# A change to a kernel

A Trainium2 kernel in Tile for eight cores. Each change is traced through the code before it is run; then its result is given, and at the end why.

## The inputs

From the reference program:

~~~python
kernel_name = 'mk_vit_tower_postln_d1_tok_img768_r4_c92eb0'
~~~

The reference program's inputs, by name, type and shape, before any split over the cores:

~~~text
x: bfloat16 [128, 3, 64, 64]
L0_tok_W: bfloat16 [768, 192]
L0_attn_w_q: bfloat16 [192, 768]
L0_attn_w_k: bfloat16 [192, 768]
L0_attn_w_v: bfloat16 [192, 768]
L0_attn_w_o: bfloat16 [768, 192]
L0_attn_b_o: bfloat16 [192]
L0_ffn_gate_w: bfloat16 [192, 16]
L0_ffn_gate_b: bfloat16 [16]
L0_ffn_fc1_w: bfloat16 [16, 192, 384]
L0_ffn_fc1_b: bfloat16 [16, 384]
L0_ffn_ln_w: bfloat16 [16, 384]
L0_ffn_ln_b: bfloat16 [16, 384]
L0_ffn_fc2_w: bfloat16 [16, 384, 192]
L0_ffn_fc2_b: bfloat16 [16, 192]
~~~

## The kernel

This version passes the check below.

~~~python
import concourse.bass as bass
import concourse.tile as tile
from concourse import mybir
from concourse.masks import make_identity
from concourse.libnrt import PhysicalAddress, get_dma_mask_from_physical, logical_to_physical_core_id
from concourse.kernels.custom_comms.operand import DstId, remote_transfer
BF = mybir.dt.bfloat16
F32 = mybir.dt.float32
ACT = mybir.ActivationFunctionType
OP = mybir.AluOpType
AX = mybir.AxisListType
EPS = 1e-5
ORDER = [0, 1] + list(range(6, 16)) + [2, 3, 4, 5]
NCOEF = 12
NE = 16
def input_shard_spec():
    return {"x": (("core_a", "core_b", "hbm"), None, None, None)}
def kernel(tc, ins, outs):
    nc = tc.nc
    ins = {k: v[tuple(slice(None) for _ in v.shape)] for k, v in ins.items()}
    x = ins["x"]
    out = outs[0][:, :, :]
    with (
        tc.sbuf_pool(name="sb", bufs=1) as sb,
        tc.psum_pool(name="ps", bufs=1) as ps,
        tc.manual_schedule(engines={mybir.EngineType.PE, mybir.EngineType.Pool, mybir.EngineType.DVE, mybir.EngineType.Activation}),
    ):
        cnt = [0]
        def S(shape, dt=BF, name=None):
            cnt[0] += 1
            n = name or f"s{cnt[0]}"
            return sb.tile(shape, dt, name=n, tag=n)
        def P(bank, shape, dt=F32):
            cnt[0] += 1
            n = f"p{cnt[0]}"
            return ps.tile(shape, dt, name=n, tag=n, offset=bank * 2048)
        x_sb = S([128, 3, 512], name="x_sb")
        W_sb = S([128, 2, 3, 192], name="W_sb")
        wq_sb = S([96, 2, 768], name="wq_sb")
        wk_sb = S([96, 2, 768], name="wk_sb")
        wv_sb = S([96, 2, 768], name="wv_sb")
        wo_sb = S([128, 6, 192], name="wo_sb")
        gw_sb = S([97, 2, NE], name="gw_sb")
        fc1_sb = S([97, 2, NE, 384], name="fc1_sb")
        fc2_sb = S([128, NE, 3, 192], name="fc2_sb")
        ln_sb = S([32, 384], name="ln_sb")
        bo_sb = S([128, 192], name="bo_sb")
        fb_sb = S([128, 192], name="fb_sb")
        cs_sb = S([128, 192], name="cs_sb")
        ident = S([128, 128], name="ident")
        xv = x.rearrange("b c (z p) w -> c b z (p w)", p=8)
        nc.sync.dma_start(out=x_sb[:, 0], in_=xv[0])
        nc.gpsimd.dma_start(out=x_sb[:, 1], in_=xv[1])
        nc.sync.dma_start(out=x_sb[:, 2], in_=xv[2])
        make_identity(nc, ident[:])
        nc.sync.dma_start(out=W_sb[:], in_=ins["L0_tok_W"].rearrange("(u q c) e -> q u c e", u=2, c=3))
        for t, n in ((wq_sb, "q"), (wk_sb, "k"), (wv_sb, "v")):
            nc.sync.dma_start(out=t[:], in_=ins["L0_attn_w_" + n].rearrange("(j p) n -> p j n", j=2))
        nc.gpsimd.dma_start(out=ln_sb[0:16], in_=ins["L0_ffn_ln_w"])
        nc.gpsimd.dma_start(out=ln_sb[16:32], in_=ins["L0_ffn_ln_b"])
        nc.vector.memset(bo_sb[:], 0.0)
        nc.vector.memset(fb_sb[:], 0.0)
        nc.gpsimd.dma_start(out=bo_sb[0:1], in_=ins["L0_attn_b_o"].unsqueeze(0))
        f2v = ins["L0_ffn_fc2_w"].rearrange("e (p k) d -> p e k d", k=3)
        f1v = ins["L0_ffn_fc1_w"].rearrange("e (j p) h -> p j e h", j=2)
        def load2(c):
            es = slice(c * 4, c * 4 + 4)
            nc.sync.dma_start(out=fc2_sb[:, es], in_=f2v[:, es])
        def load1(c):
            es = slice(c * 4, c * 4 + 4)
            for j in range(2):
                nc.sync.dma_start(out=fc1_sb[0:96, j, es], in_=f1v[:, j, es])
        load2(0)
        nc.sync.dma_start(out=wo_sb[:], in_=ins["L0_attn_w_o"].rearrange("(k p) n -> p k n", p=128))
        load2(1)
        load1(0)
        load2(2)
        load2(3)
        load1(1)
        load1(2)
        load1(3)
        warm = S([128, 512], name="warm")
        actw = S([128, 1], name="actw")
        mA = S([128, 128], name="mA")
        mB = S([128, 192], name="mB")
        nc.vector.memset(warm[:], 0.0)
        nc.scalar.activation(out=actw[:], in_=warm[:, 0:1], func=ACT.Exp)
        nc.gpsimd.dma_start(out=gw_sb[0:96], in_=ins["L0_ffn_gate_w"].rearrange("(j p) n -> p j n", j=2))
        nc.gpsimd.dma_start(out=gw_sb[96:97, 1], in_=ins["L0_ffn_gate_b"].unsqueeze(0))
        nc.gpsimd.dma_start(out=fb_sb[0:16], in_=ins["L0_ffn_fc2_b"])
        nc.gpsimd.dma_start(out=fc1_sb[96:97, 1], in_=ins["L0_ffn_fc1_b"].unsqueeze(0))
        nc.vector.memset(mA[:], 0.0)
        nc.vector.memset(mB[:], 0.0)
        mAv = mA[:].rearrange("p (a h c) -> p a h c", h=2, c=16)
        mBv = mB[:].rearrange("p (a h c) -> p a h c", h=2, c=16)
        nc.vector.memset(mAv[0:1, :, 0], 1.0)
        nc.vector.memset(mAv[32:33, :, 1], 1.0)
        nc.vector.memset(mBv[0:1, :, 1], -1e30)
        nc.vector.memset(mBv[32:33, :, 0], -1e30)
        mhalf = S([128, 2], F32, name="mhalf")
        nc.gpsimd.memset(mhalf[:], -0.5)
        onesq = S([128, 128], name="onesq")
        nc.gpsimd.memset(onesq[:], 1.0)
        lnZ = S([128, 3, 520], name="lnZ")
        nc.vector.memset(lnZ[:], 0.0)
        w2p = S([128, NE, 3, 194], name="w2p")
        nc.gpsimd.memset(w2p[:, :, :, 192:193], 1.0)
        h1T = S([97, 2, 256], name="h1T")
        nc.gpsimd.memset(h1T[96:97, :, :], 1.0)
        ge = S([128, 2, 20], F32, name="ge")
        g3 = S([128, 2, 8], F32, name="g3")
        comb = S([128, 2, NE], F32, name="comb")
        coef = S([128, 2, 128], name="coef")
        for i in range(5):
            nc.gpsimd.memset(ge[:, :, 15 + i:16 + i], -1.0 - i)
            nc.gpsimd.memset(g3[:, :, 3 + i:4 + i], -1.0 - i)
        nc.gpsimd.memset(comb[:, :, 0:1], 1.0)
        nc.gpsimd.memset(coef[:], 0.0)
        epst = S([128, 1], F32, name="epst")
        nc.gpsimd.memset(epst[:], EPS)
        every = S([128, 8, 384], name="every")
        sel = S([128, 128], name="sel")
        nc.vector.memset(sel[:], 0.0)
        nident = S([128, 128], name="nident")
        def sel_copy():
          nc.vector.tensor_scalar_mul(out=nident[:], in0=ident[:], scalar1=-1.0)
          nc.vector.tensor_copy(
            out=sel[0:16].rearrange("p (g s) -> p s g", s=32)[:, 8:12],
            in_=ident[0:16, 0:16].rearrange("p (i g) -> p i g", g=4),
        )
        def evac(i, out, in_):
            (nc.vector.tensor_copy if i % 2 == 0 else nc.scalar.copy)(out=out, in_=in_)
        def warmup(n, bank):
            pw = P(bank, [128, 512])
            for _ in range(n):
                nc.tensor.matmul(pw[:], warm[:, 0:128], warm[:], start=True, stop=True)
        warmup(5, 7)
        p_h0T = [P(6 + j, [96, 256]) for j in range(2)]
        p_sc = [P(4, [128, 2, 512]), P(6, [128, 2, 512])]
        def mask(hf):
            for i in range(2):
                nc.tensor.matmul(p_sc[hf][:, i, 0:192], mA[:], mB[:], start=True, stop=True)
        x2 = S([128, 3, 4, 128], name="x2")
        xT = S([128, 3, 2, 256], name="xT")
        def relayout(c):
            nc.vector.tensor_copy(
                out=x2[:, c].rearrange("k w (p v) -> k w p v", p=8),
                in_=x_sb[:, c, :].rearrange("k (p w v) -> k w p v", p=8, w=4),
            )
        def patch_t(c):
            for w2 in range(2):
                pt = P(2 * c + w2, [128, 2, 128], BF)
                for i in range(2):
                    nc.tensor.transpose(pt[:, i, :], x2[:, c, w2 * 2 + i], ident[:])
                evac(
                    w2,
                    xT[:, c].rearrange("q u (r w) -> q w r u", w=4)[:, w2 * 2:w2 * 2 + 2],
                    pt[:].rearrange("q w (r u) -> q w r u", u=2),
                )
        relayout(0)
        relayout(1)
        patch_t(0)
        relayout(2)
        patch_t(1)
        patch_t(2)
        sel_copy()
        nc.vector.memset(every[:, 0:4], 0.0)
        for c in range(3):
            for u in range(2):
                for j in range(2):
                    i = c * 2 + u
                    nc.tensor.matmul(
                        p_h0T[j][:], W_sb[:, u, c, j * 96:j * 96 + 96], xT[:, c, u], start=i == 0, stop=i == 5,
                        skip_group_check=True,
                    )
        h0T = S([96, 2, 256], name="h0T")
        for j in range(2):
            evac(j, h0T[:, j], p_h0T[j][:])
        nc.vector.memset(every[:, 4:8], 0.0)
        mask(0)
        p_ln = P(3, [128, 3, 32], BF)
        for k in range(3):
            nc.tensor.transpose(p_ln[:, k], ln_sb[:, k::3], ident[0:32, 0:32])
        lnT = S([128, 3, 16], F32, name="lnT")
        nc.scalar.copy(out=lnT[:], in_=p_ln[:, :, 0:16])
        lnZv = lnZ[:].rearrange("p k (i s) -> p k i s", s=130)[:, :, :, 0:128]
        lnZv = lnZv.rearrange("p k i (g q) -> p k i g q", q=32)
        for w in range(2):
            nc.scalar.copy(
                out=lnZv[:, :, :, :, w],
                in_=p_ln[:, :, w * 16:w * 16 + 16].rearrange("p k (i g) -> p k i g", g=4),
            )
        qk = S([128, 6, 2, 256], name="qk")
        def proj_qk(m, bank):
            pq = P(bank, [128, 2, 256])
            for i, w in enumerate((wq_sb, wk_sb)):
                for j in range(2):
                    nc.tensor.matmul(
                        pq[:, i], w[:, j, m * 128:m * 128 + 128], h0T[:, j], start=j == 0, stop=j == 1
                    )
            evac(0 if m in (1, 3) else 1, qk[:, m], pq[:])
        def scores(hf):
            for h in range(hf * 6, hf * 6 + 6):
                for t in range(2):
                    for g in range(4):
                        r = slice((h % 2) * 64, (h % 2) * 64 + 64)
                        cs = slice(t * 128 + g * 32, t * 128 + g * 32 + 32)
                        o = t * 96 + (h // 2 - hf * 3) * 32
                        nc.tensor.matmul(
                            p_sc[hf][g * 32:g * 32 + 32, h % 2, o:o + 32],
                            qk[r, h // 2, 0, cs], qk[r, h // 2, 1, cs],
                            start=False, stop=True, skip_group_check=True,
                        )
        mx = S([128, 2, 2, 6], name="mx")
        sm = S([128, 2, 2, 6], F32, name="sm")
        pe_ = S([128, 2, 2, 6, 32], name="pexp")
        pn = S([128, 2, 2, 6, 32], name="pnorm")
        pT = S([128, 2, 2, 6, 32], name="pT")
        def scv(hf):
            return p_sc[hf][:, :, 0:192].rearrange("p i (a k) -> p i a k", k=32)
        def sm_max(hf):
            nc.vector.tensor_reduce(out=mx[:, hf], in_=scv(hf), axis=AX.X, op=OP.max)
        def sm_sub(hf):
            for i in range(2):
                nc.tensor.matmul(
                    p_sc[hf][:, i, 0:192], nident[:], mx[:, hf, i].unsqueeze(2).to_broadcast([128, 6, 32]),
                    start=False, stop=True, skip_group_check=True,
                )
        def sm_exp(hf):
            nc.scalar.activation(out=pe_[:, hf], in_=scv(hf), func=ACT.Exp, scale=0.125)
        def sm_sum(hf):
            nc.vector.tensor_reduce(out=sm[:, hf], in_=pe_[:, hf], axis=AX.X, op=OP.add)
            nc.vector.reciprocal(out=sm[:, hf], in_=sm[:, hf])
        def sm_mul(hf, eng, ks=slice(0, 2)):
            eng.tensor_tensor(
                out=pn[:, hf, ks], in0=pe_[:, hf, ks],
                in1=sm[:, hf, ks].unsqueeze(3).to_broadcast([128, ks.stop - ks.start, 6, 32]), op=OP.mult,
            )
        def sm_t(hf):
            nc.vector.transpose(
                out=pT[:, hf].rearrange("p i a b -> p (i a b)"), in_=pn[:, hf].rearrange("p i a b -> p (i a b)")
            )
        v_sb = S([128, 2, 768], name="v_sb")
        def proj_v(t, hf, bank):
            pv = P(bank, [128, 384])
            for j in range(2):
                nc.tensor.matmul(
                    pv[:], h0T[:, j, t * 128:t * 128 + 128], wv_sb[:, j, hf * 384:hf * 384 + 384],
                    start=j == 0, stop=j == 1,
                )
            return t, hf, pv
        def keep_v(t, hf, pv):
            nc.scalar.copy(out=v_sb[:, t, hf * 384:hf * 384 + 384], in_=pv[:])
        def prep_w2(e, eng):
            if eng is nc.gpsimd:
                eng.tensor_tensor(
                    out=w2p[:, e, :, 0:192], in0=fc2_sb[:, e],
                    in1=lnT[:, :, e].unsqueeze(2).to_broadcast([128, 3, 192]), op=OP.mult,
                )
            else:
                for k in range(3):
                    eng.tensor_scalar_mul(out=w2p[:, e, k, 0:192], in0=fc2_sb[:, e, k], scalar1=lnT[:, k, e:e + 1])
        p_res = [P(2 + t, [128, 192]) for t in range(2)]
        def residual(t):
            nc.tensor.matmul(p_res[t][:], onesq[:], bo_sb[:], start=True, stop=False, skip_group_check=True)
            for i in range(6):
                c, u = divmod(i, 2)
                nc.tensor.matmul(
                    p_res[t][:], xT[:, c, u, t::2], W_sb[:, u, c, :], start=False, stop=False, skip_group_check=True
                )
        for m, bank in enumerate((0, 1, 2, 3, 0)):
            proj_qk(m, bank)
        for i, (w, bank) in enumerate(((wq_sb, 1), (wk_sb, 2))):
            pq = P(bank, [128, 256])
            for j in range(2):
                nc.tensor.matmul(pq[:], w[:, j, 640:768], h0T[:, j], start=j == 0, stop=j == 1)
            evac(1 - i, qk[:, 5, i], pq[:])
        scores(0)
        sm_max(0)
        mask(1)
        scores(1)
        sm_max(1)
        sm_sub(0)
        sm_exp(0)
        pv = [proj_v(0, 0, 0)]
        sm_sub(1)
        sm_exp(1)
        pv += [proj_v(1, 0, 1), proj_v(0, 1, 4), proj_v(1, 1, 5)]
        for p in pv:
            keep_v(*p)
        residual(0)
        residual(1)
        sm_sum(0)
        for e in (2, 3, 0):
            prep_w2(e, nc.gpsimd)
        sm_mul(0, nc.gpsimd)
        sm_sum(1)
        sm_mul(1, nc.gpsimd, slice(0, 1))
        sm_mul(1, nc.vector, slice(1, 2))
        sm_t(0)
        sm_t(1)
        nc.scalar.activation(out=actw[:], in_=epst[:], func=ACT.Sqrt)
        p_cs = P(7, [128, 192])
        def cs_rows(i):
            for k in range(3):
                for g in range(4):
                    e = 4 * i + g
                    nc.tensor.matmul(
                        p_cs[32 * g:32 * g + 32], lnZ[:, k, e * 32:e * 32 + 32], fc2_sb[:, e, k],
                        start=False, stop=i == 3 and k == 2, skip_group_check=True, tile_position=(0, 32 * g),
                    )
        mu = S([128, 4, 192], F32, name="mu")
        def centre(i):
            wc = w2p[:, ORDER[NCOEF + i], :, 0:192]
            nc.vector.scalar_tensor_tensor(
                out=wc, in0=mu[:, i].unsqueeze(1).to_broadcast([128, 3, 192]), scalar=-1.0 / 384, in1=wc,
                op0=OP.mult, op1=OP.add,
            )
        for e in (4, 5, 1, 6, 7, 8, 9, 10, 11, 12):
            prep_w2(e, nc.gpsimd)
        late = [(e, k) for e in (13, 14, 15) for k in range(3)]
        def prep_late():
            if late:
                e, k = late.pop(0)
                nc.gpsimd.tensor_tensor(
                    out=w2p[:, e, k, 0:192], in0=fc2_sb[:, e, k],
                    in1=lnT[:, k, e:e + 1].to_broadcast([128, 192]), op=OP.mult,
                )
        OT = S([128, 6, 2, 4, 32], name="OT")
        p_o = [P(b, [128, 6, 2, 32]) for b in (0, 1, 4, 5)]
        for hf in range(2):
            for h in range(hf * 6, hf * 6 + 6):
                for t in range(2):
                    for g in range(4):
                        pr = slice(g * 32, g * 32 + 32)
                        nc.tensor.matmul(
                            p_o[g][(h % 2) * 64:(h % 2) * 64 + 64, h // 2, t],
                            v_sb[pr, t, h * 64:h * 64 + 64], pT[pr, hf, h % 2, t * 3 + h // 2 - hf * 3],
                            start=True, stop=True, skip_group_check=True, tile_position=(g * 32, (h % 2) * 64),
                        )
        for g in range(4):
            evac(g, OT[:, :, :, g, :], p_o[g][:])
        nc.tensor.matmul(p_cs[:], sel[:], fb_sb[:], start=True, stop=False, skip_group_check=True)
        def sums(n, pm):
            for i in range(2):
                for k in range(3):
                    nc.tensor.matmul(
                        pm[:, i], onesq[:], w2p[:, ORDER[NCOEF + n * 2 + i], k, 0:192], start=k == 0, stop=k == 2
                    )
        def keep_sums(n, pm):
            nc.scalar.copy(out=mu[:, n * 2:n * 2 + 2], in_=pm[:])
        p_mu0 = P(6, [128, 2, 192])
        sums(0, p_mu0)
        keep_sums(0, p_mu0)
        cs_rows(0)
        for t in range(2):
            for k in range(6):
                nc.tensor.matmul(
                    p_res[t][:], OT[:, k].rearrange("p a g q -> p (a g q)")[:, t::2], wo_sb[:, k],
                    start=False, stop=k == 5, skip_group_check=True,
                )
        def norm_apply(out_, src, st):
            nc.vector.tensor_scalar(
                out=out_, in0=src, scalar1=st[0][:, 0:1], scalar2=st[1][:], op0=OP.subtract, op1=OP.mult
            )
        acc = [S([128, 192], F32, name=f"acc{t}") for t in range(2)]
        h1b = S([128, 2, 192], name="h1b")
        p_mu1 = P(4, [128, 2, 192])
        sums(1, p_mu1)
        cs_rows(1)
        st1 = [[S([128, n], F32, name=f"l1{n}_{t}") for n in (6, 2, 1)] for t in range(2)]
        def bn(t, src, st):
            nc.vector.bn_stats(out=st[0][:], in_=src)
        def rstd(st):
            nc.vector.bn_aggr(out=st[1][:], in_=st[0][:])
            nc.scalar.activation(out=st[2][:], in_=st[1][:, 1:2], func=ACT.Sqrt, bias=epst[:])
        def rec(st):
            nc.vector.reciprocal(out=st[2][:], in_=st[2][:])
        bn(0, p_res[0][:], st1[0])
        rstd(st1[0])
        bn(1, p_res[1][:], st1[1])
        rec(st1[0])
        rstd(st1[1])
        keep_sums(1, p_mu1)
        norm_apply(h1b[:, 0], p_res[0][:], st1[0][1:])
        rec(st1[1])
        norm_apply(h1b[:, 1], p_res[1][:], st1[1][1:])
        nc.scalar.activation(out=actw[:], in_=epst[:], func=ACT.Gelu)
        p_hT = [P(t, [96, 2, 128], BF) for t in range(2)]
        for t in range(2):
            for j in range(2):
                nc.tensor.transpose(p_hT[t][:, j], h1b[:, t, j * 96:j * 96 + 96], ident[:])
            nc.vector.tensor_copy(out=h1T[0:96, :, t * 128:t * 128 + 128], in_=p_hT[t][:])
            if t == 0:
                cs_rows(2)
        av = S([128, NE, 2], F32, name="av")
        combr = S([128, NE, 2], F32, name="combr")
        coefv = coef[:].rearrange("p t (g s) -> p t s g", s=32)
        def coefm(e):
            return coef[:, :, 32 * (e % 4) + 2 * (e // 4)]
        gts = {}
        hs = {}
        pgs = {}
        gbank = [0]
        def next_bank():
            gbank[0] += 1
            return (gbank[0] - 1) % 4
        def dve_sq(i):
            return i in (1, 5, 9, 14)
        def fc1(i):
            e = ORDER[i]
            ph = P(4 + (i % 2) * 2, [128, 3, 256])
            for k in range(3):
                for j in range(2):
                    K = 96 + j
                    nc.tensor.matmul(
                        ph[:, k], fc1_sb[0:K, j, e, k::3], h1T[0:K, j], start=j == 0, stop=j == 1
                    )
            hs[i] = ph
        def gelu(i):
            e = ORDER[i]
            ph = hs.pop(i)
            gt = sb.tile([128, 3, 256], BF, name="gt", tag="gt", bufs=4)
            for ks in ((slice(0, 2), slice(2, 3)) if i == 0 else (slice(0, 3),)):
                nc.scalar.activation(out=gt[:, ks], in_=ph[:, ks], func=ACT.Gelu)
            g2 = sb.tile([128, 3, 256], BF, name="g2", tag="g2", bufs=4)
            gts[e] = (gt, g2)
            if not dve_sq(i) and i < NE - 1:
                act_square(i)
        def act_square(i):
            gt, g2 = gts[ORDER[i]]
            nc.scalar.activation(out=g2[:], in_=gt[:], func=ACT.Square)
        def square(e):
            gt, g2 = gts[e]
            nc.vector.tensor_tensor(out=g2[:], in0=gt[:], in1=gt[:], op=OP.mult)
        def fc2(e):
            gt, g2 = gts[e]
            pgs[e] = P(next_bank(), [128, 2, 256])
            for t in range(2):
                for k in range(3):
                    nc.tensor.matmul(
                        pgs[e][:, t, 0:193], gt[:, k, t * 128:t * 128 + 128], w2p[:, e, k, 0:193],
                        start=k == 0, stop=k == 2, skip_group_check=True,
                    )
        def sumsq(e):
            gt, g2 = gts.pop(e)
            for t in range(2):
                for k in range(3):
                    nc.tensor.matmul(
                        pgs[e][:, t, 193:194], g2[:, k, t * 128:t * 128 + 128], onesq[:, 0:1],
                        start=k == 0, stop=k == 2, skip_group_check=True,
                    )
        sts = {}
        def stat(e, p=None):
            stat_a(e)
            if p is not None:
                scale(p)
            stat_b(e)
            if p is not None and p in ORDER[:NCOEF]:
                nc.vector.scalar_tensor_tensor(
                    out=coefm(p), in0=sts[p][0][:], scalar=-1.0 / 384, in1=av[:, p], op0=OP.mult, op1=OP.mult
                )
            stat_c(e)
        def stat_a(e):
            sts[e] = [sb.tile([128, 2], F32, name=n, tag=n, bufs=3) for n in ("sv", "rr", "w")]
            nc.vector.tensor_copy(out=sts[e][0][:], in_=pgs[e][:, :, 192])
        def stat_b(e):
            sv, rr, w = sts[e]
            nc.vector.scalar_tensor_tensor(
                out=w[:], in0=sv[:], scalar=-1.0 / 384, in1=sv[:], op0=OP.mult, op1=OP.mult
            )
        def stat_c(e):
            sv, rr, w = sts[e]
            nc.vector.scalar_tensor_tensor(
                out=w[:], in0=w[:], scalar=384 * EPS, in1=pgs[e][:, :, 193], op0=OP.add, op1=OP.add
            )
            nc.gpsimd.tensor_tensor(out=rr[:], in0=w[:], in1=mhalf[:], op=OP.pow)
            prep_late()
        def scale(p):
            nc.vector.tensor_tensor(out=av[:, p], in0=sts[p][1][:], in1=combr[:, p], op=OP.mult)
        def accum(p, ts=(0, 1)):
            for t in ts:
                nc.vector.scalar_tensor_tensor(
                    out=acc[t][:], in0=pgs[p][:, t, 0:192], scalar=av[:, p, t:t + 1], in1=acc[t][:],
                    op0=OP.mult, op1=OP.add,
                )
        p_g = P(6, [128, 2, NE])
        pgv = [p_g[:, t] for t in range(2)]
        for t in range(2):
            if t:
                cs_rows(3)
                nc.scalar.copy(out=cs_sb[:], in_=p_cs[:])
            for j in range(2):
                K = 96 + j
                nc.tensor.matmul(
                    pgv[t], h1T[0:K, j, t * 128:t * 128 + 128], gw_sb[0:K, j], start=j == 0, stop=j == 1
                )
        fc1(0)
        fc1(1)
        ngm = S([128, 2], F32, name="ngm")
        gs = S([128, 2], F32, name="gs")
        gd = S([128, 2, 15], F32, name="gd")
        gth = S([128, 2, 15], F32, name="gth")
        gdn = S([128, 2, 15], F32, name="gdn")
        g8 = S([128, 2, 8], F32, name="g8")
        gr = S([128, 2, 20], F32, name="gr")
        gsrc = p_g[:, :, 1:16]
        nc.vector.tensor_reduce(out=ngm[:], in_=gsrc, axis=AX.X, op=OP.max)
        nc.vector.tensor_tensor(
            out=gd[:], in0=gsrc, in1=ngm[:].unsqueeze(2).to_broadcast([128, 2, 15]), op=OP.subtract
        )
        nc.scalar.activation(out=gth[:], in_=gd[:], func=ACT.Tanh, scale=0.5)
        gelu(0)
        gelu(1)
        for t in range(2):
            norm_apply(acc[t][:], p_res[t][:], st1[t][1:])
        nc.vector.tensor_scalar(out=gdn[:], in0=gth[:], scalar1=-1.0, scalar2=1.0, op0=OP.mult, op1=OP.add)
        nc.vector.reciprocal(out=gdn[:], in_=gdn[:])
        nc.vector.scalar_tensor_tensor(
            out=ge[:, :, 0:15], in0=gth[:], scalar=1.0, in1=gdn[:], op0=OP.add, op1=OP.mult
        )
        nc.vector.tensor_reduce(out=gs[:], in_=ge[:, :, 0:15], axis=AX.X, op=OP.add)
        for t in range(2):
            nc.vector.max(out=g8[:, t], in_=ge[:, t, 0:15])
        nc.vector.tensor_copy(out=g3[:, :, 0:3], in_=g8[:, :, 0:3])
        for t in range(2):
            nc.vector.match_replace(out=gr[:, t], in_to_replace=g3[:, t], in_values=ge[:, t], imm_value=0.0)
        square(ORDER[1])
        nc.vector.tensor_tensor(out=gr[:], in0=ge[:], in1=gr[:], op=OP.subtract)
        nc.vector.reciprocal(out=gs[:], in_=gs[:])
        nc.vector.tensor_tensor(
            out=comb[:, :, 1:16], in0=gr[:, :, 0:15], in1=gs[:].unsqueeze(2).to_broadcast([128, 2, 15]), op=OP.mult
        )
        combT = comb[:].rearrange("p t e -> p e t")
        nc.vector.tensor_scalar_mul(out=combr[:], in0=combT, scalar1=384.0 ** 0.5)
        combv = comb[:].rearrange("p t (i g) -> p t i g", g=4)
        nc.vector.tensor_copy(out=coefv[:, :, 1:9:2], in_=combv)
        nc.vector.tensor_copy(out=coefv[:, :, 8:12], in_=combv)
        p_fT = P(4, [128, 2, 128], BF)
        cT = S([128, 2, 128], name="cT")
        p_f = P(5, [128, 2, 192])
        for i in range(NE - 2):
            e = ORDER[i]
            fc2(e)
            fc1(i + 2)
            if i + 2 == NE - 1:
                for t in range(2):
                    nc.tensor.transpose(p_fT[:, t], coef[:, t], ident[:])
            gelu(i + 2)
            sumsq(e)
            if dve_sq(i + 1) and i:
                square(ORDER[i + 1])
            if i + 2 == NE - 1:
                nc.vector.tensor_copy(out=cT[:], in_=p_fT[:])
            if i < NE - 3:
                stat(e, ORDER[i - 1] if i else None)
                if i:
                    accum(ORDER[i - 1])
            if i in (0, 5, 6, 9):
                centre((0, 5, 6, 9).index(i))
        fin = S([128, 2, 192], name="fin")
        st2 = [[S([128, n], F32, name=f"l2{n}_{t}") for n in (6, 2, 1)] for t in range(2)]
        e12, e13, e14, e15 = ORDER[12:]
        act_square(NE - 1)
        nc.scalar.activation(out=actw[:], in_=epst[:], func=ACT.Sqrt)
        fc2(e14)
        for t in range(2):
            nc.tensor.matmul(p_f[:, t], cT[:, t], cs_sb[:], start=True, stop=True)
        sumsq(e14)
        fc2(e15)
        sumsq(e15)
        def correct(t):
            nc.vector.tensor_tensor(out=acc[t][:], in0=acc[t][:], in1=p_f[:, t], op=OP.add)
        stat_a(e13)
        scale(e12)
        stat_b(e13)
        accum(e12, [0])
        stat_c(e13)
        accum(e12, [1])
        stat_a(e14)
        correct(0)
        stat_b(e14)
        correct(1)
        stat_c(e14)
        stat_a(e15)
        scale(e13)
        stat_b(e15)
        accum(e13, [0])
        stat_c(e15)
        accum(e13, [1])
        scale(e14)
        accum(e14, [0])
        scale(e15)
        accum(e15, [0])
        accum(e14, [1])
        bn(0, acc[0][:], st2[0])
        accum(e15, [1])
        rstd(st2[0])
        bn(1, acc[1][:], st2[1])
        rstd(st2[1])
        rec(st2[0])
        norm_apply(fin[:, 0], acc[0][:], st2[0][1:])
        rec(st2[1])
        norm_apply(fin[:, 1], acc[1][:], st2[1][1:])
        fflat = fin[:].rearrange("p t d -> p (t d)")
        ov = out.rearrange("(r z) n d -> r (z n d)", r=8).rearrange("r (p f) -> p r f", p=128)
        groups = [[1], [2], [4, 5], [3, 6], [7]]
        with tc.collective(replica_groups=[list(range(8))], shared_outs=[every[:]], sems=len(groups)) as cc:
            for arm in tc.SwitchCoreId([mybir.EngineType.Pool], n=512):
                rank = arm.logical % 8
                base = arm.logical - rank
                n4 = arm.node_id_4
                phys = [logical_to_physical_core_id((base + r) % 128, n4, trn_type="TRN2") for r in range(8)]
                mask = [get_dma_mask_from_physical(p, phys[0]) for p in phys]
                if rank:
                    pa = PhysicalAddress.from_phys(phys[0])
                    for t in range(2):
                        cc.remote_dma(
                            every[:, rank, t * 192:t * 192 + 192], fin[:, t],
                            remote_sem=cc.sems[[rank in g for g in groups].index(True)], pid=pa.pnc,
                            routing_id=pa.rid, dma_engine_mask=mask[rank],
                        )
                else:
                    cc.wait_entry_barrier(synchronizes=[every[:]])
                    for sem, rs in zip(cc.sems, groups):
                        n = sum(2 * bin(mask[r]).count("1") for r in rs)
                        cc.wait_inc(sem, n, acquire=[every[:, r] for r in rs])
        nc.sync.dma_start(out=ov[:, 0], in_=fflat)
        for eng, g in zip((nc.sync, nc.scalar, nc.sync, nc.scalar, nc.sync), groups):
            rs = slice(g[0], g[-1] + 1, g[-1] - g[0] or 1)
            eng.dma_start(out=ov[:, rs], in_=every[:, rs])
~~~

## The check

Each version is built for the chip and then run in the instruction-level simulator with its race detector on. The run must end, and the outputs must be finite and agree with the reference within bounds. A version can fail by a data race, a semaphore race, a deadlock, NaN or inf, wrong values, a read of memory that it has not written, or a refusal by the build. The simulator fills memory that was never written with NaN and refuses most reads of bytes that still belong to an earlier tile. Tile gives a tile its slot at its first write; tiles of one tag take their slots in the order in which the code first writes them, while other ready work may be reordered; a deadlock over slots is found when the kernel is built.

## Change 1, to the kernel above

~~~diff
--- before.py
+++ after.py
@@ -316,11 +316,11 @@
                 out=wc, in0=mu[:, i].unsqueeze(1).to_broadcast([128, 3, 192]), scalar=-1.0 / 384, in1=wc,
                 op0=OP.mult, op1=OP.add,
             )
-        for e in (4, 5, 1, 6, 7, 8, 9, 10, 11, 12):
+        for e in (4, 5, 1, 6, 7, 8, 9, 10, 11):
             prep_w2(e, nc.gpsimd)
-        late = [(e, k) for e in (13, 14, 15) for k in range(3)]
-        def prep_late():
-            if late:
+        late = [(e, k) for e in (12, 13, 14, 15) for k in range(3)]
+        def prep_late(n):
+            for _ in range(min(n, len(late))):
                 e, k = late.pop(0)
                 nc.gpsimd.tensor_tensor(
                     out=w2p[:, e, k, 0:192], in0=fc2_sb[:, e, k],
@@ -425,7 +425,7 @@
                 nc.scalar.activation(out=gt[:, ks], in_=ph[:, ks], func=ACT.Gelu)
             g2 = sb.tile([128, 3, 256], BF, name="g2", tag="g2", bufs=4)
             gts[e] = (gt, g2)
-            if not dve_sq(i) and i < NE - 1:
+            if not dve_sq(i) and 0 < i < NE - 1:
                 act_square(i)
         def act_square(i):
             gt, g2 = gts[ORDER[i]]
@@ -475,7 +475,7 @@
                 out=w[:], in0=w[:], scalar=384 * EPS, in1=pgs[e][:, :, 193], op0=OP.add, op1=OP.add
             )
             nc.gpsimd.tensor_tensor(out=rr[:], in0=w[:], in1=mhalf[:], op=OP.pow)
-            prep_late()
+            prep_late(2 if e in ORDER[0:4:3] else 1)
         def scale(p):
             nc.vector.tensor_tensor(out=av[:, p], in0=sts[p][1][:], in1=combr[:, p], op=OP.mult)
         def accum(p, ts=(0, 1)):
@@ -512,6 +512,7 @@
         nc.scalar.activation(out=gth[:], in_=gd[:], func=ACT.Tanh, scale=0.5)
         gelu(0)
         gelu(1)
+        act_square(0)
         for t in range(2):
             norm_apply(acc[t][:], p_res[t][:], st1[t][1:])
         nc.vector.tensor_scalar(out=gdn[:], in0=gth[:], scalar1=-1.0, scalar2=1.0, op0=OP.mult, op1=OP.add)
@@ -542,21 +543,26 @@
         for i in range(NE - 2):
             e = ORDER[i]
             fc2(e)
+            if i == 1:
+                sumsq(ORDER[0])
+                stat(ORDER[0])
+                centre(0)
             fc1(i + 2)
             if i + 2 == NE - 1:
                 for t in range(2):
                     nc.tensor.transpose(p_fT[:, t], coef[:, t], ident[:])
             gelu(i + 2)
+            if i == 0:
+                continue
             sumsq(e)
-            if dve_sq(i + 1) and i:
+            if dve_sq(i + 1):
                 square(ORDER[i + 1])
             if i + 2 == NE - 1:
                 nc.vector.tensor_copy(out=cT[:], in_=p_fT[:])
             if i < NE - 3:
-                stat(e, ORDER[i - 1] if i else None)
-                if i:
-                    accum(ORDER[i - 1])
-            if i in (0, 5, 6, 9):
+                stat(e, ORDER[i - 1])
+                accum(ORDER[i - 1])
+            if i in (5, 6, 9):
                 centre((0, 5, 6, 9).index(i))
         fin = S([128, 2, 192], name="fin")
         st2 = [[S([128, n], F32, name=f"l2{n}_{t}") for n in (6, 2, 1)] for t in range(2)]
~~~

### Trace

1. The hunks in order.
 - Pool list: `prep_w2` drops expert 12; `late` grows from 9 to 12 items; `prep_late(n)` pops up to n. Touches `w2p[:, 12..15]`.
 - `gelu`: index 0 no longer squares inline (`0 < i`). Touches `g2` of index 0.
 - `stat_c`: calls `prep_late(2 ...)` for experts in `ORDER[0:4:3]`, otherwise 1.
 - After `gelu(1)`: `act_square(0)` on the scalar engine.
 - Loop: at i = 1, after `fc2`, come `sumsq(ORDER[0])`, `stat(ORDER[0])`, `centre(0)`; i = 0 leaves by `continue`; the `i` guards go; `centre` stays at i = 5, 6, 9. Touches `pgs` banks 0 and 1, tags gt, g2, sv, rr, w, and `w2p[:, 2]`.

2. Late preparation. `ORDER` is 0, 1, 6, 7, 8, 9, 10, 11, 12, 13, 14, 15, 2, 3, 4, 5, so `ORDER[0:4:3]` is [0, 7]. Is each `w2p` slab written before its `fc2`? Cumulative pops by stat index: 0→2, 1→3, 2→4, 3→6, 4→7, 5→8, 6→9, 7→10, 8→11, 9→12. Expert 12 is complete at index 1 (trip 1) and read by `fc2` in trip 8. Expert 13 is complete at index 3 and read in trip 9. Expert 14 is complete at index 6 and read in trip 10. Expert 15 is complete at index 9, trip 9, and read in trip 11. Every write precedes its read in the code, so a dependency is recorded. Later calls take `min(1, 0)` = 0 trips and pop nothing from an empty list.

3. Does any other reader use `w2p[:, 12]` earlier? `sums` reads `ORDER[12..15]`, experts 2, 3, 4, 5; `centre` writes the same four. Those are prepared by `(2, 3, 0)` and `(4, 5, ...)`, both kept. `cs_rows` reads `fc2_sb`, not `w2p`. Column 192 of every slab is set by the early memset. No early reader of 12 exists.

4. The popped operation is the same Pool `tensor_tensor` with SBUF operands only: `fc2_sb`, `lnT`, `w2p`. The Trainium skill's PSUM page bars GpSimd from PSUM; no PSUM operand is present. `fc2_sb` for 12 comes with `load2(3)`, and `lnT` spans all 16 experts.

5. Deferred square. For i = 0 `gelu` writes `gt` in two slices, allocates `g2`, records `gts[0]`, and skips the square. `gelu(1)` is followed by `act_square(0)`, which finds `gts[ORDER[0]]` still present because the only pop is in `sumsq`. Does `sumsq(0)` read `g2` before it is written? Its call is at i = 1 of the loop, after `act_square(0)` in code. The first writes of g2 remain index 0 (scalar), index 1 (`square(ORDER[1])` on the vector engine before the loop), index 2, index 3. Indices 1 to 14 keep their earlier square paths, and index 15 keeps its explicit call.

6. Slots of gt and g2, four each. Before trip 1 indices 0, 1, 2 are live. In trip 1 the order is `fc2(1)`, `sumsq(0)`, `fc1(3)`, `gelu(3)`: the fourth slot is filled. In trip 2 `gelu(4)` needs a slot; gt 0 has its readers `fc2(0)` and `act_square(0)`, g2 0 has `sumsq(0)`, all earlier on their engines. Middle trip 4: `gelu(6)` writes g2 6 before `square(ORDER[5])` writes g2 5; live then are 4, 5 and 6, since `sumsq` of 3 came in trip 3, so three slots suffice. Last trip 13: `gelu(15)` makes 13, 14, 15 live. No stall closes on itself.

7. PE order across trips 0 and 1: `fc2(0)` bank 0, `fc1(2)` banks 4–5, `fc2(1)` bank 1, `sumsq(0)` bank 0, `fc1(3)` banks 6–7, `sumsq(1)` bank 1. Could `sumsq(0)` with start clear another open group's bits? The PSUM page says a start clears bits over the whole bank on the written quadrants, not data. In bank 0 both `fc2(0)` groups ended with k = 2, so none is open. `fc2(1)` is in another bank. The cleared columns keep their data and are only read afterwards.

8. Bank collision: `stat_a(0)` reads column 192 of bank 0 while `sumsq(0)` writes column 193? The same page counts bank and quadrant, not address. Both use the tile `pgs[0]`, and `sumsq` is traced first, so a same-bank dependency holds the vector read. The later accesses `stat_c(0)` and `accum(0)` follow on the vector queue, with no PE write to that tile left. While they run PE writes bank 1 or 4–7.

9. Reuse of bank 0: `fc2` in trip 4 takes bank 0. Its predecessor's last accessor is `accum(ORDER[0])`, still in trip 1. Bank 1 ends with `accum(ORDER[1])` in trip 2, needed in trip 5. Banks 2 and 3 follow `p_res`, whose last reads are the `norm_apply` pair before the loop.

10. Statistics slots, three of each tag. `stat(0)` allocates first in trip 1, then `stat(1, 0)` allocates the second, scales 0 with `sts[0][1]`, and writes `coefm(0)` from `sts[0][0]`. Index 3 allocates the fourth in trip 3, after those readers. `combr`, `comb` and the `coefv` copies all precede the loop, so `coefm(0)` is not overwritten by a later copy.

11. Could the engines wait in a ring in trip 1? Vector `stat_c(0)` waits for `sumsq(0)`, which waits for `fc2(1)` (needs `gelu(1)` and `w2p[:, 1]`) and for `act_square(0)`. The scalar engine runs that square before `gelu(2)`, needing only `gelu(0)`. `fc1(2)` needs `gelu(0)` to have read banks 4–5. The pow on Pool waits for `stat_c(0)`, and its backlog of nine slabs waits on early DMAs and on `lnT`, written before the loop. `sumsq(1)` needs `square(ORDER[1])`, ahead of the loop on the vector queue. Each chain ends at earlier work.

12. `centre(0)` now runs in trip 1, after `keep_sums(0)` and the `sums` reads; its slab, expert 2, is read by `fc2` in trip 12. Indices for i = 5, 6, 9 are 1, 2, 3, read in trips 13 and afterwards. Each slab is centred exactly once.

13. The `continue` at i = 0 omits `sumsq`, `stat` and `centre`, all reissued in trip 1; the square, cT and accum branches were false at i = 0 anyway. The sum of 16 experts and the tail are complete.

14. Weighing: the riskiest new access is the delayed `sumsq(0)` into bank 0 beside the vector reads; the order `sumsq(ORDER[0])` then `stat(ORDER[0])` on one tile closes it. Nothing found breaks data, slots or order, so a pass is forecast.

Verdict before the run: it passes the check (chance of passing: 92 in 100).

### Result

The version passed the check.

## Why change 1 passed

A near version read memory that it had not written, or went out of bounds:

~~~text
concourse.bass_interp.WorkerFailure: Worker process crashed during simulation: 1 (exit code 1), 2 (exit code 1), 3 (exit code 1), 4 (exit code 1), 5 (exit code 1), 6 (exit code 1), 7 (exit code 1), 8 (exit code 1)
Worker 1 raised RuntimeError: Attempt to read data for sbuf tensor w2p_167 (id: 27) accessed memory that's partially uninitialized
(The other workers' errors are in this exception's `raised`, and on stderr.)
~~~

From that version to this one:

~~~diff
--- before.py
+++ after.py
@@ -320,6 +320,6 @@
             prep_w2(e, nc.gpsimd)
         late = [(e, k) for e in (12, 13, 14, 15) for k in range(3)]
-        def prep_late():
-            if late:
+        def prep_late(n):
+            for _ in range(min(n, len(late))):
                 e, k = late.pop(0)
                 nc.gpsimd.tensor_tensor(
@@ -476,5 +476,5 @@
             )
             nc.gpsimd.tensor_tensor(out=rr[:], in0=w[:], in1=mhalf[:], op=OP.pow)
-            prep_late()
+            prep_late(2 if e in ORDER[0:4:3] else 1)
         def scale(p):
             nc.vector.tensor_tensor(out=av[:, p], in0=sts[p][1][:], in1=combr[:, p], op=OP.mult)
~~~

The likeliest break was the order of the delayed `w2p` slabs. Moving expert 12 into `late` makes twelve slab writes, while `fc2` reads expert 15, `ORDER[11]`, in trip 11 before that trip's `stat`. With one pop per `stat_c`, the calls through trip 10 make eleven pops; the twelfth, expert 15 with k = 2, comes in trip 11 after `fc2(e)` has been written. That matches the near version's message, "sbuf tensor w2p_167 ... partially uninitialized". The message names the tensor but not the slab, so the slab follows from the count.

`prep_late(2 if e in ORDER[0:4:3] else 1)` takes two pops for experts 0 and 7, and `for _ in range(min(n, len(late)))` performs them. The twelfth pop then falls in trip 9, two trips before its reader. In the kernel before the change nine items at one per call ended in trip 8.

The deciding rule is in the code and the check: a dependency can only tie a read to a write that the code has already made, and the simulator refuses most reads of bytes not yet written, `fc2`'s read of `w2p` among them.

The moved `sumsq(ORDER[0])` holds as well: `act_square(0)` stands before the loop, and `stat(ORDER[0])` follows on the same `pgs` tile.

The trace in hindsight. The forecast was right, and step 2 decided it: its pop counts recount correctly, with twelve pops reached at index 9 against a read in trip 11.

Step 8 is false in "While they run PE writes bank 1 or 4–7". `accum(ORDER[0])` follows `stat` of index 1, which needs `sumsq(1)`; the tensor engine may by then be in trip 2, where `fc2` writes bank 2. It is harmless, since bank 0 is not rewritten until trip 4.

The pass settles, in the build and the simulator, the doubts about g2 slots, the statistics slots and the wait chain of step 11; it settles nothing about a chip, which was not run.

To carry over. When work is moved into a queue drained a fixed number of items per call, count the items done before the call that first reads the last one, including whether that trip reads before it drains.
